# A change to a kernel

A Trainium2 kernel in raw Bass. Each change is traced through the code before it is run; then its result is given, and at the end why.

## The inputs

From the reference program:

~~~python
kernel_name = 'mk_gnn_preln_d2_gnn_r8_4cfd62'
~~~

The reference program's inputs, by name, type and shape:

~~~text
x: float32 [6250, 128]
src: int32 [200000]
dst: int32 [200000]
edge_attr_64: float32 [200000, 64]
edge_weight: float32 [200000]
L0_gnn_We1: float32 [64, 128]
L0_gnn_be1: float32 [128]
L0_gnn_We2: float32 [128, 128]
L0_gnn_be2: float32 [128]
L0_gnn_Wt: float32 [1, 128]
L0_gnn_bt: float32 [128]
L0_gnn_Wn1: float32 [256, 128]
L0_gnn_bn1: float32 [128]
L0_gnn_Wn2: float32 [128, 128]
L0_gnn_bn2: float32 [128]
L1_gnn_W1: float32 [128, 128]
L1_gnn_b1: float32 [128]
L1_gnn_W2: float32 [128, 128]
L1_gnn_b2: float32 [128]
~~~

## The kernel

This version passes the check below. Parts that the changes do not touch are left out, as marked.

~~~python
from contextlib import ExitStack
import concourse.bass as bass
from concourse import mybir
F32 = mybir.dt.float32
F32R = mybir.dt.float32r
BF16 = mybir.dt.bfloat16
F16 = mybir.dt.float16
I32 = mybir.dt.int32
ALU = mybir.AluOpType
ACT = mybir.ActivationFunctionType
AX = mybir.AxisListType
P = 128
D = 128
K_EDGE = 64
N_NODES = 6250
N_EDGES = 200000
EPS = 1e-5
NT = -(-N_NODES // P)
GT = 7
NG = NT // GT
N_PAD = NT * P
assert NG * GT == NT
TB = 4
BLK = TB * P
RING = 4
NPAIR = -(-N_EDGES // (2 * BLK * RING)) * RING
NBODY = NPAIR // RING
NB = 2 * NPAIR
NTILE = NB * TB
E_PAD = NTILE * P
W_LOG2 = 6
W = 1 << W_LOG2
ACC = N_PAD + W
NBP = 98
NBJ = NB // NBP
assert NBP * NBJ == NB
MAX_SWEEPS = N_PAD // W + 1
FULL_TILES = N_EDGES // P
TAIL = N_EDGES % P
assert TAIL in (0, 32, 64, 96)
CW = 10
CK = CW * NT
VT = 6
VH = VT // 2
CB = 5
NCB = 26
NWIN = CB * NCB
NH = NWIN // 2
C_NODES = NWIN * CW
assert CB > RING and NCB % 2 == 0 and CK <= 512 and NWIN % 2 == 0 and NH <= P and NCB < NBODY
ROUND = 1.5 * 2.0 ** 23
VISIT = 2048
MAX_VISITS = -(-NTILE // VT)
assert NTILE <= VISIT and VISIT * (MAX_VISITS + 1) < 2 ** 24
NP3 = 3
ZK = NP3 * NP3
def gnn_program(nc, x, ea, ew, src, src_tiles, dst_tiles, dst_blocks, We1, be1, We2, be2, Wt, bt, Wn1, bn1, Wn2, bn2,
                W1, b1, W2, b2, out):
    ctx = ExitStack()
    with ctx:
        def sb(name, shape, dt=F32):
            return ctx.enter_context(nc.sbuf_tensor(name, shape, dt))
        def sem(name):
            return ctx.enter_context(nc.semaphore(name))
        def dram(name, shape, dt=F32):
            return nc.dram_tensor(name, shape, dt, kind="Internal").ap()
        table0 = dram("table0", (N_PAD, D))
        table1 = dram("table1", (N_PAD, NP3 * D), BF16)
        ew_rows = dram("ew_rows", (ZK, E_PAD), BF16)
        base_d = dram("base_d", (NB,), I32)
        great_d = dram("great_d", (NB,), I32)
        tleast_d = dram("tleast_d", (NTILE,), I32)
        tgreat_d = dram("tgreat_d", (NTILE,), I32)
        win_d = dram("win_d", (NWIN,), I32)
        xs = sb("xs", [P, NT, D])
        nodes = sb("nodes", [P, NT, D])
        acc = sb("acc", [P, 2, ACC])
        stats = sb("stats", [P, NT, 6])
        mean = sb("mean", [P, NT])
        half = sb("half", [P, NT])
        var = sb("var", [P, NT])
        rstd = sb("rstd", [P, NT])
        shift = sb("shift", [P, NT])
        count_n = sb("count_n", [P, NT])
        we1 = sb("we1", [P, D])
        we2 = sb("we2", [P, D])
        wn1a = sb("wn1a", [P, D])
        wn1b = sb("wn1b", [P, D])
        wn2 = sb("wn2", [P, D])
        w1 = sb("w1", [P, D])
        w2 = sb("w2", [P, D])
        cols = sb("cols", [P, 4])
        be1_c, be2_c, bt_c, b1_c = (cols[:, i:i + 1] for i in range(4))
        bn1_r = sb("bn1_r", [P, D])
        bn2_r = sb("bn2_r", [P, D])
        b2_r = sb("b2_r", [P, D])
        wt_f = sb("wt_f", [ZK, D])
        wt_p = sb("wt_p", [ZK, NP3, D], BF16)
        wt9 = sb("wt9", [ZK, D], BF16)
        ones = sb("ones", [P, P], F32R)
        iota_s = sb("iota_s", [P, W])
        EC = E_PAD // P
        CROW = CB * CW
        HOT = VT * (P + CK) // 2
        sizes = [EC, NP3 * EC // 2, RING * BLK, RING * BLK, 2 * BLK]
        arena = sb("arena", [P, max(sum(sizes), 2 * (NTILE + VT) + 2 * NT * CROW + HOT)])
        cuts = [sum(sizes[:i]) for i in range(len(sizes) + 1)]
        ew_f, ew_p, ea_s, ew_s, hid = (arena[:, a:b] for a, b in zip(cuts, cuts[1:]))
        ew_p = ew_p.bitcast(BF16).rearrange("p (i c) -> p i c", i=NP3)
        ea_s = ea_s.rearrange("p (u c) -> p u c", u=RING)
# ... lines 111 to 115 left out
        src_t, rel_add = (arena[:, at + i * NTILE:at + (i + 1) * NTILE] for i in range(2))
        src_i = rel_add.bitcast(I32)
        c_sums = [arena[:, at + j * NT * CROW:at + (j + 1) * NT * CROW].rearrange("p (a n) -> p a n", a=NT) for j in (0, 1)]
        at += 2 * NT * CROW
        hot_src = arena[:, at:at + VT * P // 2].bitcast(BF16).rearrange("p (t c) -> p t c", t=VT)
        at += VT * P // 2
# ... lines 122 to 125 left out
        great = sb("great", [NBP, NBJ], I32)
        base_all = sb("base_all", [P, NB], I32)
        base_now = sb("base_now", [1, NB], I32)
        great_all = sb("great_all", [P, NB], I32)
        params = sb("params", [1, 4], I32)
        blk_up = sb("blk_up", [1, NB])
        tleast = sb("tleast", [NBP, NBJ, TB], I32)
        tgreat = sb("tgreat", [NBP, NBJ, TB], I32)
# ... lines 134 to 136 left out
        win_row = sb("win_row", [1, NWIN], I32)
        win_off = sb("win_off", [P, NWIN])
        iota_b = sb("iota_b", [P, P], F16)
        iota_k = sb("iota_k", [P, CK], F16)
        zeros = sb("zeros", [1, CK], BF16)
        rel = sb("rel", [P, NTILE])
        idx = sb("idx", [P, RING, 2 * TB], I32)
        RROW = RING * 2 * TB * D
        big = sb("big", [P, RROW * NP3 // 2])
        assert RROW * NP3 // 2 == RROW + 2 * TB * D + 2 * BLK
        rows = big[:, 0:RROW].rearrange("p (u q t d) -> p u q t d", u=RING, q=2, t=TB)
        msg_flat = big[:, RROW:RROW + 2 * TB * D]
        msg = msg_flat.rearrange("p (q t d) -> p q t d", q=2, t=TB)
        tw = big[:, RROW + 2 * TB * D:RROW + 2 * TB * D + 2 * BLK].rearrange("p (q c) -> p q c", q=2)
        rows1 = big[:, :].bitcast(BF16).rearrange("p (u q t i d) -> p u q t i d", u=RING, q=2, t=TB, i=NP3)
        parts = big[:, 0:2 * GT * D * NP3 // 2].bitcast(BF16).rearrange("p (s t i d) -> p s t i d", s=2, t=GT, i=NP3)
        left = big[:, GT * D * NP3:GT * D * NP3 + GT * D].rearrange("p (t d) -> p t d", t=GT)
        ef = sb("ef", [P, 2, BLK])
        half_at = RROW + 2 * TB * D - GT * D
        stages, stages2 = ([a[:, 0:GT * D].rearrange("p (t d) -> p t d", t=GT) for a in pair] for pair in (
            (big[:, RROW + 2 * TB * D:], big[:, half_at:]),
            (ef[:, :, :].rearrange("p q c -> p (q c)"), big[:, half_at - GT * D:])))
        assert NBJ * BLK + 2 * NB <= half_at - GT * D and GT * D * (NP3 + 1) <= RROW + 2 * TB * D
        dst_b = big[0:NBP, 0:NBJ * BLK].bitcast(I32).rearrange("p (j c) -> p j c", j=NBJ)
        cand_row, span_row = big[0:1, NBJ * BLK:NBJ * BLK + NB], big[0:1, NBJ * BLK + NB:NBJ * BLK + 2 * NB].bitcast(I32)
        acc_flat = acc[:, :, :].rearrange("p s n -> p (s n)")
        tleast_all, tgreat_all = (acc_flat[:, i * NTILE:(i + 1) * NTILE].bitcast(I32) for i in (0, 1))
        meets, firsts = (acc_flat[:, i * NTILE:(i + 1) * NTILE] for i in (2, 3))
        tile_up = ew_f
        assert 4 * NTILE <= 2 * ACC and NTILE == EC
        hot = sb("hot", [P, 2, TB, W], F32R)
        hot1 = sb("hot1", [P, 2, TB, W], BF16)
        BANK = 512
        ps = ctx.enter_context(nc.psum_tensor("ps", [P, 8 * BANK], F32))
# ... lines 171 to 178 left out
        p_cst = ps[:, 3 * BANK:3 * BANK + CROW]
        p_turn, p_prod = ([ps[:, q * BANK:q * BANK + GT * D].rearrange("p (t d) -> p t d", t=GT) for q in pair]
                          for pair in ((0, 4), (2, 6)))
        ident = sb("ident", [P, P])
        x_loaded = [sem(f"x_loaded{g}") for g in range(NG)]
        params_loaded = sem("params_loaded")
        dst_loaded = sem("dst_loaded")
        ew_loaded = sem("ew_loaded")
        consts_made = sem("consts_made")
        base_made = sem("base_made")
# ... lines 189 to 212 left out
        z_done = sem("z_done")
        hid_mm = sem("hid_mm")
        ef_mm = sem("ef_mm")
        pre_mm = sem("pre_mm")
        agg_mm = sem("agg_mm")
        tw_made = sem("tw_made")
        hid_made = sem("hid_made")
        ef_made = sem("ef_made")
        pre_made = sem("pre_made")
        msg_made = sem("msg_made")
        acc_added = sem("acc_added")
        hot_made = sem("hot_made")
        rel_made = sem("rel_made")
        rel1_made = sem("rel1_made")
        windows_moved = sem("windows_moved")
        x1_chain = sem("x1_chain")
        x1_stats = sem("x1_stats")
        out_chain = sem("out_chain")
        counts_moved = sem("counts_moved")
        acc_staged = sem("acc_staged")
        upd_mm = sem("upd_mm")
        x1_made = sem("x1_made")
        normed1 = sem("normed1")
        staged1 = sem("staged1")
        turned1 = sem("turned1")
        acc1_made = sem("acc1_made")
        idx1_loaded = [sem(f"idx1_loaded{u}") for u in range(RING)]
        gathered1 = [[sem(f"gathered1{u}{q}") for q in (0, 1)] for u in range(RING)]
        slot1_free = sem("slot1_free")
        hot1_made = sem("hot1_made")
        acc1_added = sem("acc1_added")
        tile_ends_loaded = sem("tile_ends_loaded")
        tile_up_made = sem("tile_up_made")
        win_made = sem("win_made")
        win_stored = sem("win_stored")
        win_loaded = sem("win_loaded")
        src_loaded = sem("src_loaded")
        c_hot = sem("c_hot")
        c_hot_free = sem("c_hot_free")
# ... lines 252 to 266 left out
        N_PARAMS = 16
        block = ctx.enter_context(nc.Block())
        def load_params(engine):
            return (engine.value_load(params[0:1, 0:1], min_val=1, max_val=MAX_SWEEPS),
                    engine.value_load(params[0:1, 1:2], min_val=0, max_val=NBODY - NCB - 1),
                    engine.value_load(params[0:1, 2:3], min_val=NCB + 1, max_val=MAX_SWEEPS * NBODY),
                    engine.value_load(params[0:1, 3:4], min_val=NCB + 1, max_val=NBODY))
        def body_at(start, b):
            return nc.s_assert_within(start + b, 0, NBODY - 1,
                                      skip_runtime_bounds_check_because="b ends at NBODY - start")
        def group(ap, g):
            return ap[:, bass.ds(g * GT, GT)]
        def acc_group(g, which=0):
            v = acc[:, which, 0:N_PAD].rearrange("f (p t) -> f t p", t=NT)
            return v[:, bass.ds(g * GT, GT), :]
        @block.sync
        def _(sp):
            for g in range(NG):
                sp.dma_start(xs[:, g * GT:(g + 1) * GT, :],
                             x[:, g * GT * D:(g + 1) * GT * D].rearrange("p (t d) -> p t d", d=D))\
                  .then_inc(x_loaded[g], 16)
                if g == 0:
                    sp.dma_start(dst_b, dst_blocks).then_inc(dst_loaded, 16)
                    sp.dma_start(dst_t[:, :], dst_tiles).then_inc(dst_loaded, 16)
            for to, of in ((wn1a, Wn1[0:D, :]), (wn1b, Wn1[D:2 * D, :]), (we2, We2), (wn2, Wn2), (w1, W1), (w2, W2)):
                sp.dma_start(to[:, :], of).then_inc(params_loaded, 16)
            for q in (0, 1):
                sp.dma_start(we1[q * K_EDGE:(q + 1) * K_EDGE, :], We1).then_inc(params_loaded, 16)
            with nc.allow_non_contiguous_dma(reason="four bias columns"):
                for i, b in enumerate((be1, be2, bt, b1)):
                    sp.dma_start(cols[:, i:i + 1], b.rearrange("(p a) -> p a", a=1)).then_inc(params_loaded, 16)
            for to, b in ((bn1_r, bn1), (bn2_r, bn2), (b2_r, b2)):
                sp.dma_start(to[:, :], b.rearrange("(a d) -> a d", a=1).to_broadcast([P, D])).then_inc(params_loaded, 16)
            sp.dma_start(wt_f[:, :], Wt.to_broadcast([ZK, D])).then_inc(params_loaded, 16)
            sp.dma_start(ew_f, ew).then_inc(ew_loaded, 16)
            sp.wait_ge(base_made, 2)
            sp.dma_start(base_d.rearrange("(p j) -> p j", j=NBJ), least[:, :]).then_inc(base_stored, 16)
            sp.dma_start(great_d.rearrange("(p j) -> p j", j=NBJ), great[:, :]).then_inc(base_stored, 16)
            sp.dma_start(tleast_d.rearrange("(p j) -> p j", p=NBP), tleast[:, :, :].rearrange("p j t -> p (j t)"))\
              .then_inc(base_stored, 16)
            sp.dma_start(tgreat_d.rearrange("(p j) -> p j", p=NBP), tgreat[:, :, :].rearrange("p j t -> p (j t)"))\
              .then_inc(base_stored, 16)
            sp.wait_ge(base_stored, 64)
            one_row = base_d.rearrange("(a n) -> a n", a=1)
            great_one = great_d.rearrange("(a n) -> a n", a=1)
            sp.dma_start(great_all[:, :], great_one.to_broadcast([P, NB])).then_inc(base_loaded, 16)
            sp.dma_start(base_all[:, :], one_row.to_broadcast([P, NB])).then_inc(base_loaded, 16)
            for to, of in ((tleast_all, tleast_d), (tgreat_all, tgreat_d)):
                sp.dma_start(to[0:NH, :], of.rearrange("(a n) -> a n", a=1).to_broadcast([NH, NTILE]))\
                  .then_inc(tile_ends_loaded, 16)
# ... lines 317 to 323 left out
            sp.wait_ge(sweeps_made, 1)
            sweeps, start, total, bodies = load_params(sp)
            t0 = table0.rearrange("(p t) d -> p t d", t=NT)
            with sp.Fori(0, NG) as g:
                sp.wait_ge(nodes_made, g + 1)
                sp.dma_start(t0[:, bass.ds(g * GT, GT), :], nodes[:, bass.ds(g * GT, GT), :]).then_inc(table0_stored, 16)
            sp.wait_ge(ew_stored, 16 * ZK)
            ew_v = ew_rows.rearrange("k (n q c) -> k n q c", q=2, c=BLK)
            with sp.Fori(0, sweeps) as s:
                with sp.Fori(0, NBODY) as b:
                    for u in range(RING):
                        pair = b * RING + u
                        sp.wait_ge(slot_free, s * NPAIR + b * RING + u + 1)
                        sp.dma_start(idx[:, u, :], src[bass.ds(pair, 1), :, :].rearrange("a p t -> p (a t)"))\
                          .then_inc(idx_loaded[u], 16)
                        sp.dma_start(ea_s[:, u, :], ea[bass.ds(pair, 1), :, :].rearrange("a p c -> p (a c)"))\
                          .then_inc(in_loaded[u], 16)
                        sp.dma_start(ew_s[:, u, :, :], ew_v[:, bass.ds(pair, 1), :, :].rearrange("k a q c -> k (a q) c"))\
                          .then_inc(in_loaded[u], 16)
            sp.wait_ge(win_made, 2)
            for h in (0, 1):
                sp.dma_start(win_d[h * NH:(h + 1) * NH].rearrange("(p a) -> p a", a=1), win_i[0:NH, h:h + 1])\
                  .then_inc(win_stored, 16)
            sp.wait_ge(win_stored, 32)
            sp.dma_start(win_row[:, :], win_d.rearrange("(a n) -> a n", a=1)).then_inc(win_loaded, 16)
            sp.wait_ge(acc_added, sweeps * NB)
            sp.dma_start(src_i, src_tiles).then_inc(src_loaded, 16)
            sp.dma_start(count_n[:, :], acc[0:1, 1, 0:N_PAD].rearrange("a (p t) -> a p t", t=NT)).then_inc(counts_moved, 16)
            t1 = table1.rearrange("(p t) d -> p t d", t=NT)
            for g in range(NG):
                sp.wait_ge(parts_made, g + 1)
                sp.dma_start(t1[:, g * GT:(g + 1) * GT, :], parts[:, g % 2].rearrange("p t i d -> p t (i d)"))\
                  .then_inc(table1_stored[g % 2], 16)
            body = sp.alloc_register("body")
            sp.reg_mov(body, 0)
            with sp.Fori(0, sweeps) as s:
                with sp.Fori(0, bodies) as b:
                    done = sp.snap(body, min_val=0, max_val=MAX_SWEEPS * NBODY)
                    for u in range(RING):
                        pair = body_at(start, b) * RING + u
                        sp.wait_ge(slot1_free, done * RING + u + 1)
                        sp.dma_start(idx[:, u, :], src[bass.ds(pair, 1), :, :].rearrange("a p t -> p (a t)"))\
                          .then_inc(idx1_loaded[u], 16)
                    sp.reg_add(body, body, 1)
            ov = out.rearrange("p (t d) -> p t d", d=D)
            with sp.Fori(0, NG) as g:
                sp.wait_ge(out_made, g + 1)
                sp.dma_start(ov[:, bass.ds(g * GT, GT), :], xs[:, bass.ds(g * GT, GT), :]).then_inc(out_stored, 16)
            sp.wait_ge(out_stored, 16 * NG)
        @block.gpsimd
        def _(pool):
            pool.memset(ident[:, :], 0.0).then_inc(consts_made, 1)
            pool.memset(ones[:, :].bitcast(F32), 1.0).then_inc(consts_made, 1)
            pool.iota(iota_s[:, :], pattern=[[1, W]], base=0, channel_multiplier=0,
                      allow_small_or_imprecise_dtypes=True).then_inc(consts_made, 1)
            for to, pattern, base, step in ((iota_b, [[1, P]], 0, 0), (iota_k, [[1, CK]], 0, 0),
                                            (blk_up, [[1, NB]], 1, 0),
                                            (win_low, [[0, 1]], 0, CW), (win_off, [[CK, NWIN]], 0, 0)):
                pool.iota(to[:, :], pattern=pattern, base=base, channel_multiplier=step,
                          allow_small_or_imprecise_dtypes=True).then_inc(consts_made, 1)
            pool.memset(zeros[:, :], 0.0).then_inc(consts_made, 1)
            pool.wait_ge(consts_made, 9)
            pool.affine_select(out=ident[:, :], in_=ident[:, :], compare_op=ALU.not_equal, fill=1.0,
                               base=0, pattern=[[-1, P]], channel_multiplier=1).then_inc(consts_made, 1)
            pool.wait_ge(ew_loaded, 16)
            pool.wait_ge(params_loaded, 16 * N_PARAMS)
            n = 0
            for whole, pieces in ((ew_f, ew_p), (wt_f[:, :], wt_p[:, :, :])):
                for i in range(NP3):
                    last = pool.tensor_copy(pieces[:, i, :], whole)
                    if i < NP3 - 1:
                        last.then_inc(pool_chain, 1)
                        pool.wait_ge(pool_chain, n + 1)
                        pool.tensor_tensor(whole, whole, pieces[:, i, :], ALU.subtract).then_inc(pool_chain, 1)
                        pool.wait_ge(pool_chain, n + 2)
                        n += 2
                last.then_inc(ew_split, 1)
            pool.wait_ge(ew_split, 2)
            pool.iota(tile_up, pattern=[[1, NTILE]], base=1, channel_multiplier=0,
                      allow_small_or_imprecise_dtypes=True).then_inc(tile_up_made, 1)
            pool.wait_ge(sweeps_made, 1)
            sweeps, start, total, bodies = load_params(pool)
            def gathers(table, to, loaded, free, landed, times):
                with pool.Fori(0, times) as b:
                    for u in range(RING):
                        pool.wait_ge(free, b * RING + u + 1)
                        pool.wait_ge(loaded[u], b * 16 + 16)
                        pool.sem_inc(pairs_begun, 1)
                        for q in (0, 1):
                            for t in range(TB):
                                at = q * TB + t
                                pool.indirect_dma_start(
                                    to(u, q, t), None, table,
                                    bass.IndirectOffsetOnAxis(ap=idx[:, u, at:at + 1], axis=0))\
                                    .then_inc(landed[u][q], 16)
            pool.wait_ge(table0_stored, 16 * NG)
            gathers(table0, lambda u, q, t: rows[:, u, q, t, :], idx_loaded, slot_free, gathered, sweeps * NBODY)
            for g in range(NG):
                pool.wait_ge(normed1, g + 1)
                if g >= 2:
                    pool.wait_ge(turned1, g - 1)
                pool.tensor_copy((stages2[0], stages[0])[g % 2], nodes[:, g * GT:(g + 1) * GT, :]).then_inc(staged1, 1)
            for s in (0, 1):
                pool.wait_ge(table1_stored[s], 16 * ((NG + 1 - s) // 2))
            gathers(table1, lambda u, q, t: rows1[:, u, q, t].rearrange("p i d -> p (i d)"), idx1_loaded, slot1_free, gathered1, total)
        @block.scalar
        def _(act):
            def root(which):
                act.wait_ge(var_made, which)
                act.activation(var[:, :], var[:, :], ACT.Sqrt).then_inc(root_made, 1)
            root(1)
            act.wait_ge(stats_made, 1)
            for g in range(NG):
# ... lines 437 to 439 left out
                for t in range(g * GT, (g + 1) * GT):
                    i = act.activation(stages[g % 2][:, t - g * GT, :], xs[:, t, :], ACT.Relu,
                                       bias=shift[:, t:t + 1], scale=rstd[:, t:t + 1])
                i.then_inc(normed, 1)
            act.wait_ge(sweeps_made, 1)
            sweeps, start, total, bodies = load_params(act)
            def sigmoid(q, n):
                act.wait_ge(z_done, n)
                act.activation(tw[:, q, :], p_z, ACT.Sigmoid, bias=bt_c).then_inc(tw_made, 1)
            def hidden(q, n):
                act.wait_ge(hid_mm, n)
                act.activation(hid[:, q, :], p_hid[q], ACT.Relu, bias=be1_c).then_inc(hid_made, 1)
            def message(q, n):
                act.wait_ge(pre_made, n)
                m = msg[:, q, :, :].rearrange("p t d -> p (t d)")
                act.activation(m, m, ACT.Relu).then_inc(msg_made, 1)
            def pair_step(b, u, first):
                n = b * (2 * RING) + 2 * u
                if not first:
                    act.wait_ge(ef_made, n)
                sigmoid(0, n + 1)
                hidden(0, n + 1)
                if not first:
                    message(0, n - 1)
                hidden(1, n + 2)
                if not first:
                    message(1, n)
                sigmoid(1, n + 2)
            act.wait_ge(params_loaded, 16 * N_PARAMS)
            for u in range(RING):
                pair_step(0, u, u == 0)
            with act.Fori(1, sweeps * NBODY) as b:
                for u in range(RING):
                    pair_step(b, u, False)
            message(0, sweeps * NB)
            message(1, sweeps * NB)
            act.wait_ge(acc_added, sweeps * NB)
            for g in range(NG):
                if g >= 2:
                    act.wait_ge(upd_mm, g - 1)
                act.activation(stages[g % 2], acc_group(g), ACT.Copy).then_inc(acc_staged, 1)
            root(2)
            act.wait_ge(stats_made, 2)
            for g in range(NG):
                for u in range(GT):
                    t = g * GT + u
                    i = act.activation(nodes[:, t, :],
                                       xs[:, t, :], ACT.Relu,
                                       bias=shift[:, t:t + 1], scale=rstd[:, t:t + 1])
                i.then_inc(normed1, 1)
                act.wait_ge(normed1, g + 1)
                if g >= 2:
                    act.wait_ge(table1_stored[g % 2], 16 * (g // 2))
                act.activation(parts[:, g % 2, :, 0, :], nodes[:, g * GT:(g + 1) * GT, :], ACT.Copy).then_inc(parts_first, 1)
            def move_windows(k, half, windows):
                for i in windows:
                    act.wait_ge(c_built, k * CB + i + 1)
                    act.activation(c_sums[half].rearrange("p a (i n) -> p i n a", i=CB)[:, i, :, :],
                                   p_c[(half * CB + i) % 2].rearrange("p (n a) -> p n a", a=NT), ACT.Copy).then_inc(c_moved, 1)
            def move_rows(batches):
                act.wait_ge(c_done, batches + 1)
                act.activation(c_rows[:, :], p_cs, ACT.Copy).then_inc(c_staged, 1)
            move_windows(0, 0, range(CB))
            with act.Fori(0, (NCB - 2) // 2) as kk:
# ... lines 504 to 514 left out
            for g in range(NG):
                act.wait_ge(hid2_mm, g + 1)
                if g >= 2:
                    act.wait_ge(out_mm, g - 1)
                act.activation(stages[g % 2], p_turn[g % 2], ACT.Relu, bias=b1_c).then_inc(hid2_made, 1)
        @block.tensor
        def _(pe):
            pe.wait_ge(consts_made, 10)
            pe.wait_ge(params_loaded, 16 * N_PARAMS)
            for g in range(NG + 1):
                if g < NG:
# ... lines 526 to 528 left out
                    for u in range(GT):
                        i = pe.transpose(p_turn[g % 2][:, u, :], stages[g % 2][:, u, :], ident[:, :])
                    i.then_inc(turned, 1)
                m = g - 1
                if m >= 0:
# ... lines 534 to 536 left out
                    for u in range(GT):
                        i = pe.matmul(p_prod[m % 2][:, u, :], stages2[m % 2][:, u, :], wn1a[:, :], start=True, stop=True)
                    i.then_inc(prod_made, 1)
            pe.wait_ge(sweeps_made, 1)
            sweeps, start, total, bodies = load_params(pe)
            hot_f = hot[:, :, :, :].bitcast(F32)
            def weight_product(u, q):
                pe.matmul(p_z, wt9[:, :], ew_s[:, u, q, :], start=True, stop=True).then_inc(z_done, 1)
            def hidden_product(u, q):
                k = slice(q * K_EDGE, (q + 1) * K_EDGE)
                pe.matmul(p_hid[q], we1[k, :], ea_s[k, u, :], start=True, stop=True).then_inc(hid_mm, 1)
            def edge_product(q, n):
                pe.wait_ge(hid_made, n)
                pe.matmul(p_ef[q], we2[:, :], hid[:, q, :], start=True, stop=True).then_inc(ef_mm, 1)
            def message_product(q, n):
                pe.wait_ge(ef_made, n)
                for t in range(TB):
                    i = pe.matmul(p_pre[q][:, t * D:(t + 1) * D], ef[:, q, t * P:(t + 1) * P], wn1b[:, :],
                                  start=True, stop=True)
                i.then_inc(pre_mm, 1)
            def aggregate(n):
                pe.wait_ge(msg_made, n)
                pe.wait_ge(hot_made, n)
                for q in (0, 1):
                    for t in range(TB):
                        pe.matmul(p_agg[:, q, 0, :], msg[:, q, t, :], hot_f[:, q, t, :],
                                  start=(t == 0), stop=(t == TB - 1))
                    for t in range(TB):
                        i = pe.matmul(p_agg[0:1, q, 1, :], ones[:, 0:1], hot[:, q, t, :],
                                      start=(t == 0), stop=(t == TB - 1))
                i.then_inc(agg_mm, 1)
            def pair_step(b, u, first):
                n = b * (2 * RING) + 2 * u
                pe.wait_ge(in_loaded[u], b * 32 + 32)
                weight_product(u, 0)
                hidden_product(u, 0)
                hidden_product(u, 1)
                edge_product(0, n + 1)
                pe.wait_ge(tw_made, n + 1)
                weight_product(u, 1)
                edge_product(1, n + 2)
                if not first:
                    aggregate(n)
                message_product(0, n + 1)
                message_product(1, n + 2)
            pe.wait_ge(wt_placed, 16 * NP3)
            pe.wait_ge(nodes_made, NG)
            for u in range(RING):
                pair_step(0, u, u == 0)
            with pe.Fori(1, sweeps * NBODY) as b:
                for u in range(RING):
                    pair_step(b, u, False)
            aggregate(sweeps * NB)
            for g in range(NG):
                pe.wait_ge(acc_staged, g + 1)
                if g >= 2:
                    pe.wait_ge(x1_made, g - 1)
                for u in range(GT):
                    i = pe.matmul(p_prod[g % 2][:, u, :], stages[g % 2][:, u, :], wn2[:, :], start=True, stop=True)
                i.then_inc(upd_mm, 1)
            for g in range(NG):
                pe.wait_ge(staged1, g + 1)
                if g >= 2:
                    pe.wait_ge(acc1_made, g - 1)
                for u in range(GT):
                    i = pe.transpose(p_turn[g % 2][:, u, :], (stages2[0], stages[0])[g % 2][:, u, :], ident[:, :])
                i.then_inc(turned1, 1)
            pe.wait_ge(acc1_made, NG)
            pe.sem_inc(slot1_free, RING)
            pe.sem_inc(c_done, 1)
            pe.sem_inc(c_staged, 1)
            def sum_rows(b, u):
                n = b * (2 * RING) + 2 * u
                pe.wait_ge(hot1_made, n + 2)
                for q in (0, 1):
                    pe.wait_ge(gathered1[u][q], b * (16 * TB) + 16 * TB)
                    for t in range(TB):
                        for p in range(NP3):
                            i = pe.matmul(p_agg[:, q, 0, :], rows1[:, u, q, t, p, :], hot1[:, q, t, :],
                                          start=(t == 0 and p == 0), stop=(t == TB - 1 and p == NP3 - 1))
                i.then_inc(slot1_free, 1)
            seen = pe.alloc_register("seen")
            pe.reg_mov(seen, 0)
            def count_window(k, half, i):
                entry = pe.value_load(win_row[0:1, bass.ds(k + i * NCB, 1)], min_val=0, max_val=VISIT * (MAX_VISITS + 1) - 1)
                visits = nc.s_assert_within(entry // VISIT, 1, MAX_VISITS, skip_runtime_bounds_check_because="the entry's form")
                pe.wait_ge(c_moved, k * CB + i + 1)
                pe.matmul(p_c[(half * CB + i) % 2], zeros[:, 0:P], zeros[:, :], start=True, stop=False, skip_group_check=True)
                with pe.Fori(0, visits):
                    used = pe.snap(seen, min_val=0, max_val=NWIN * MAX_VISITS * 2)
                    for h in (0, 1):
                        pe.wait_ge(c_hot, used + (h + 1))
                        for t in range(h * VH, h * VH + VH):
                            m = pe.matmul(p_c[(half * CB + i) % 2], hot_src[:, t, :], hot_key[:, t, :], start=False, stop=True,
                                          skip_group_check=True)
                        m.then_inc(c_hot_free, 1)
                    pe.reg_add(seen, seen, 2)
                pe.matmul(p_c[(half * CB + i) % 2], zeros[:, 0:P], zeros[:, :], start=False, stop=True, skip_group_check=True)\
                  .then_inc(c_built, 1)
            cuts = [NT * i // (CB - 1) for i in range(CB)]
            def row_sums(batches, half, i):
                if i == 0:
                    pe.wait_ge(c_moved, batches * CB + 2)
                    pe.wait_ge(c_staged, batches)
                for a in range(cuts[i], cuts[i + 1]):
                    m = pe.matmul(p_cs, c_sums[half][:, a, :], nodes[:, a, :], start=(a == 0), stop=(a == NT - 1))
                if i == CB - 2:
                    m.then_inc(c_done, 1)
            def turn_rows(batches):
                pe.wait_ge(c_staged, batches + 1)
                pe.wait_ge(c_added, batches)
                pe.sem_inc(turns_begun, 1)
                pe.transpose(p_cst, c_rows[:, :], ident[0:CROW, 0:CROW]).then_inc(c_turned, 1)
            pe.wait_ge(win_loaded, 16)
            pe.wait_ge(normed1, NG)
            def batch(k, half, first):
                for i in range(CB):
                    if i < RING:
                        sum_rows(k, i)
                    if i == CB - 1 and not first:
                        turn_rows(k)
                    count_window(k, half, i)
                    if i < CB - 1 and not first:
                        row_sums(k, 1 - half, i)
            batch(0, 0, True)
            with pe.Fori(0, (NCB - 2) // 2) as kk:
                for j in (0, 1):
                    batch(kk * 2 + (1 + j), (1 + j) % 2, False)
            batch(NCB - 1, (NCB - 1) % 2, False)
            for i in range(CB - 1):
# ... lines 667 to 689 left out
        def _(dve):
            step = [0]
            def chain(instruction):
                step[0] += 1
                return instruction.then_inc(dve_chain, 1)
            def settle():
                dve.wait_ge(dve_chain, step[0])
# ... lines 697 to 705 left out
            def layer_norm_scales(which):
# ... lines 707 to 723 left out
                dve.scalar_tensor_tensor(out=shift[:, :], in0=mean[:, :], scalar=-1.0, in1=rstd[:, :],
                                         op0=ALU.mult, op1=ALU.mult).then_inc(stats_made, 1)
            for g in range(NG):
                dve.wait_ge(x_loaded[g], 16)
# ... lines 728 to 751 left out
            settle()
            dve.tensor_tensor(params[:, 2:3], params[:, 3:4], params[:, 0:1], ALU.mult).then_inc(sweeps_made, 1)
            dve.wait_ge(params_loaded, 16 * N_PARAMS)
            bn1_g = bn1_r[:, :].rearrange("p (a d) -> p a d", a=1).to_broadcast([P, GT, D])
            for g in range(NG + 1):
                if g < NG:
                    x_g = xs[:, g * GT:(g + 1) * GT, :]
                    dve.wait_ge(normed, g + 1)
                    dve.tensor_tensor(x_g, x_g, stages[g % 2], ALU.add).then_inc(xh_made, 1)
                    dve.wait_ge(turned, g + 1)
                    if g >= 2:
# ... lines 763 to 773 left out
            def first_windows():
                chain(dve.tensor_copy(base_now[:, :], base_all[0:1, :]))
                chain(dve.tensor_tensor(rel[:, :].rearrange("p (n t) -> p n t", t=TB),
                                        dst_t[:, :].rearrange("p (n t) -> p n t", t=TB),
                                        base_all[:, :].rearrange("p (n a) -> p n a", a=1).to_broadcast([P, NB, TB]),
                                        ALU.subtract))
                settle()
                chain(dve.memset(rel[:, FULL_TILES + (TAIL > 0):NTILE], -float(2 * N_PAD)))
                if TAIL:
                    chain(dve.memset(rel[TAIL:P, FULL_TILES:FULL_TILES + 1], -float(2 * N_PAD)))
                settle()
            def next_windows(done, n):
                dve.tensor_scalar(rel[:, :], rel[:, :], float(W), None, ALU.subtract).then_inc(done, 1)
                dve.tensor_scalar(base_now[:, :], base_now[:, :], W, N_PAD, ALU.add, ALU.min).then_inc(done, 1)
                dve.wait_ge(done, n * 2 + 2)
                dve.sem_inc(windows_moved, 1)
            iota_t = p_iota.rearrange("p (a w) -> p a w", a=1).to_broadcast([P, TB, W])
            def one_hot(to, b, u, q):
                at = b * (RING * 2 * TB) + (2 * u + q) * TB
                r = rel[:, bass.ds(at, TB)].rearrange("p (t a) -> p t a", a=1).to_broadcast([P, TB, W])
                return dve.tensor_tensor(to[:, q, :, :], iota_t, r, ALU.is_equal)
# ... lines 795 to 800 left out
            for h in (0, 1):
# ... lines 802 to 806 left out
                chain(dve.scalar_tensor_tensor(out=meets[w, :], in0=tgreat_all[w, :], scalar=low, in1=meets[w, :],
                                               op0=ALU.is_ge, op1=ALU.mult))
                settle()
                chain(dve.scalar_tensor_tensor(out=firsts[w, :], in0=tile_up[w, :], scalar=-float(NTILE + 1), in1=meets[w, :],
                                               op0=ALU.add, op1=ALU.mult))
                settle()
                chain(dve.tensor_reduce(first, firsts[w, :], AX.X, ALU.min))
                chain(dve.tensor_tensor(meets[w, :], meets[w, :], tile_up[w, :], ALU.mult))
                settle()
                chain(dve.tensor_reduce(last, meets[w, :], AX.X, ALU.max))
# ... lines 817 to 821 left out
                settle()
                chain(dve.tensor_scalar(n, n, 1.0 / VT, 0.5 - 0.5 / VT, ALU.mult, ALU.add))
                settle()
                chain(dve.tensor_scalar(n, n, ROUND, None, ALU.add))
                settle()
                chain(dve.tensor_scalar(n, n, ROUND, None, ALU.subtract))
                settle()
                chain(dve.tensor_scalar(n, n, 1.0, float(VISIT), ALU.max, ALU.mult))
                settle()
                dve.tensor_tensor(win_i[w, h:h + 1], n, first, ALU.add).then_inc(win_made, 1)
            chain(dve.memset(acc_flat[:, 0:4 * NTILE], 0.0))
            chain(dve.memset(p_agg, 0.0))
            def window_base(blk):
                return dve.value_load(base_now[0:1, bass.ds(blk, 1)], min_val=0, max_val=N_PAD)
            def add_sums(total, blk, pairs):
                starts = [window_base(blk + q) for q in (0, 1)]
                dve.wait_ge(agg_mm, pairs)
                for q, at in enumerate(starts):
                    to = acc[:, :, bass.ds(at, W)]
                    dve.wait_ge(acc_added, total + q)
                    dve.tensor_tensor(to, p_agg[:, q, :, :], to, ALU.add).then_inc(acc_added, 1)
            def pair_step(s, b, u, first):
                total = s * NB + b * (2 * RING) + 2 * u
                for q in (0, 1):
                    dve.wait_ge(ef_mm, total + q + 1)
                    dve.wait_ge(tw_made, total + q + 1)
                    dve.scalar_tensor_tensor(out=ef[:, q, :], in0=p_ef[q], scalar=be2_c, in1=tw[:, q, :],
                                             op0=ALU.add, op1=ALU.mult).then_inc(ef_made, 1)
                if not first:
                    add_sums(total - 2, b * (2 * RING) + 2 * u - 2, s * NPAIR + b * RING + u)
                for q in (0, 1):
                    one_hot(hot, b, u, q).then_inc(hot_made, 1)
                for q in (0, 1):
                    dve.wait_ge(pre_mm, total + q + 1)
                    dve.wait_ge(gathered[u][q], (s * NBODY + b) * (16 * TB) + 16 * TB)
                    dve.tensor_tensor(msg[:, q, :, :].rearrange("p t d -> p (t d)"), p_pre[q],
                                      rows[:, u, q, :, :].rearrange("p t d -> p (t d)"), ALU.add)\
                       .then_inc(pre_made, 1)
                dve.wait_ge(pre_made, total + 2)
                dve.sem_inc(slot_free, 1)
            with dve.Fori(0, sweeps) as s:
                for u in range(RING):
                    pair_step(s, 0, u, u == 0)
                with dve.Fori(1, NBODY) as b:
                    for u in range(RING):
                        pair_step(s, b, u, False)
                add_sums(s * NB + NB - 2, NB - 2, s * NPAIR + NPAIR)
                dve.wait_ge(acc_added, s * NB + NB)
                next_windows(rel_made, s)
            dve.wait_ge(counts_moved, 16)
            def add_bias(g):
                for t in range(g * GT, (g + 1) * GT):
                    i = dve.scalar_tensor_tensor(out=xs[:, t, :], in0=bn2_r[:, :], scalar=count_n[:, t:t + 1],
                                                 in1=xs[:, t, :], op0=ALU.mult, op1=ALU.add)
                i.then_inc(x1_chain, 1)
            add_bias(0)
            for g in range(NG):
                x_g = xs[:, g * GT:(g + 1) * GT, :]
                dve.wait_ge(upd_mm, g + 1)
                dve.wait_ge(x1_chain, g + 1)
                dve.tensor_tensor(x_g, x_g, p_prod[g % 2], ALU.add).then_inc(x1_made, 1)
                if g < NG - 1:
                    add_bias(g + 1)
                dve.wait_ge(x1_made, g + 1)
                for t in range(g * GT, (g + 1) * GT):
                    i = dve.bn_stats(stats[:, t, :], xs[:, t, :])
                i.then_inc(x1_stats, 1)
            dve.wait_ge(x1_stats, NG)
            layer_norm_scales(2)
            for g in range(NG):
                dve.wait_ge(parts_first, g + 1)
                if g:
                    dve.wait_ge(parts_made, g)
                dve.tensor_tensor(left, nodes[:, g * GT:(g + 1) * GT, :], parts[:, g % 2, :, 0, :], ALU.subtract)\
                   .then_inc(parts_chain, 1)
                dve.wait_ge(parts_chain, 2 * g + 1)
                dve.tensor_copy(parts[:, g % 2, :, 1, :], left).then_inc(parts_chain, 1)
                dve.wait_ge(parts_chain, 2 * g + 2)
                dve.tensor_tensor(parts[:, g % 2, :, 2, :], left, parts[:, g % 2, :, 1, :], ALU.subtract)\
                   .then_inc(parts_made, 1)
                dve.wait_ge(turned1, g + 1)
                dve.tensor_copy(acc_group(g), p_turn[g % 2]).then_inc(acc1_made, 1)
            first_windows()
            chain(dve.tensor_copy(p_iota, iota_s[:, :]))
            settle()
            dve.wait_ge(acc1_made, NG)
            def add_sums1(batches, total, blk, pairs):
                starts = [window_base(blk + q) for q in (0, 1)]
                dve.wait_ge(c_added, batches)
                dve.wait_ge(slot1_free, pairs + RING)
                for q, at in enumerate(starts):
                    to = acc[:, 0, bass.ds(at, W)]
                    dve.wait_ge(acc1_added, total + q)
                    dve.tensor_tensor(to, p_agg[:, q, 0, :], to, ALU.add).then_inc(acc1_added, 1)
            def pair_hots(b, u):
                for q in (0, 1):
                    one_hot(hot1, b, u, q).then_inc(hot1_made, 1)
            def pair_sums(n, b, u, batches):
                add_sums1(batches, n * (2 * RING) + 2 * u, b * (2 * RING) + 2 * u, n * RING + u + 1)
            dve.wait_ge(src_loaded, 16)
            chain(dve.tensor_scalar(src_b, src_i, 1.0 / NT, 0.5 / NT - 0.5, ALU.mult, ALU.add))
            settle()
            chain(dve.tensor_scalar(src_b, src_b, ROUND, None, ALU.add))
            settle()
            chain(dve.tensor_scalar(src_b, src_b, ROUND, None, ALU.subtract))
            settle()
            chain(dve.scalar_tensor_tensor(out=src_t, in0=src_b, scalar=-float(NT), in1=src_i,
                                           op0=ALU.mult, op1=ALU.add))
            settle()
            chain(dve.scalar_tensor_tensor(out=key, in0=dst_t[:, :], scalar=float(NT), in1=src_t,
                                           op0=ALU.mult, op1=ALU.add))
            settle()
            chain(dve.tensor_scalar(rel_add, dst_t[:, :], float(C_NODES), -float(2 * N_PAD), ALU.is_lt, ALU.mult))
            settle()
            chain(dve.tensor_tensor(rel[:, :], rel[:, :], rel_add, ALU.add))
# ... lines 937 to 968 left out
            def add_rows(batches):
                dve.wait_ge(c_turned, batches)
                to = acc_c[:, bass.ds(batches - 1, 1), :, :].rearrange("p a i n -> p (a i) n")
                dve.tensor_tensor(to, p_cst.rearrange("p (i n) -> p i n", i=CB), to, ALU.add).then_inc(c_added, 1)
            def batch(k, first):
                at = body_at(start, k)
                for i in range(CB):
                    if i < RING:
                        pair_hots(at, i)
                    window_hots(k, i)
                    if i < RING:
                        pair_sums(k, at, i, 1 if first else k)
                if not first:
                    dve.wait_ge(acc1_added, k * (2 * RING) + 2 * RING)
                    add_rows(k)
# ... lines 984 to 1006 left out
            for g in range(NG):
                x_g, y = xs[:, g * GT:(g + 1) * GT, :], stages2[g % 2]
                dve.wait_ge(out_mm, g + 1)
                dve.tensor_tensor(y, p_prod[g % 2], b2_g, ALU.add).then_inc(out_chain, 1)
                dve.wait_ge(out_chain, g + 1)
                dve.scalar_tensor_tensor(out=x_g, in0=y, scalar=0.0, in1=x_g, op0=ALU.max, op1=ALU.add)\
                   .then_inc(out_made, 1)
def kernel(x, src, dst, edge_attr_64, edge_weight, **w):
# ... lines 1015 to 1017 left out
    x, src, dst, ea, ew = (np.asarray(a) for a in (x, src, dst, edge_attr_64, edge_weight))
# ... lines 1019 to 1027 left out
        "src_tiles": src.reshape(NTILE, P).T,
# ... lines 1029 to 1038 left out
    args = {k: nc.dram_tensor(f"in_{k}", a.shape, mybir.dt.from_np(a.dtype), kind="ExternalInput").ap()
            for k, a in arrays.items()}
    out = nc.dram_tensor("out", (P, NT * D), F32, kind="ExternalOutput").ap()
# ... lines 1042 to 1045 left out
~~~

## The check

Each version is built for the chip and then run in the instruction-level simulator with its race detector on. The run must end, and the outputs must be finite and agree with the reference within bounds. A version can fail by a data race, a semaphore race, a deadlock, NaN or inf, wrong values, a read of memory that it has not written, or a refusal by the build. The simulator fills memory that was never written with NaN and refuses most reads of bytes that still belong to an earlier tile.

## Change 1, to the kernel above

~~~diff
--- before.py
+++ after.py
@@ -81,7 +81,6 @@
         var = sb("var", [P, NT])
         rstd = sb("rstd", [P, NT])
         shift = sb("shift", [P, NT])
-        count_n = sb("count_n", [P, NT])
         we1 = sb("we1", [P, D])
         we2 = sb("we2", [P, D])
         wn1a = sb("wn1a", [P, D])
@@ -149,6 +148,7 @@
         msg = msg_flat.rearrange("p (q t d) -> p q t d", q=2, t=TB)
         tw = big[:, RROW + 2 * TB * D:RROW + 2 * TB * D + 2 * BLK].rearrange("p (q c) -> p q c", q=2)
         rows1 = big[:, :].bitcast(BF16).rearrange("p (u q t i d) -> p u q t i d", u=RING, q=2, t=TB, i=NP3)
+        counts = [big[0:1, s * GT * D:(s + 1) * GT * D].rearrange("p (t d) -> p t d", t=GT) for s in (0, 1)]
         parts = big[:, 0:2 * GT * D * NP3 // 2].bitcast(BF16).rearrange("p (s t i d) -> p s t i d", s=2, t=GT, i=NP3)
         left = big[:, GT * D * NP3:GT * D * NP3 + GT * D].rearrange("p (t d) -> p t d", t=GT)
         ef = sb("ef", [P, 2, BLK])
@@ -225,10 +225,8 @@
         rel_made = sem("rel_made")
         rel1_made = sem("rel1_made")
         windows_moved = sem("windows_moved")
-        x1_chain = sem("x1_chain")
         x1_stats = sem("x1_stats")
         out_chain = sem("out_chain")
-        counts_moved = sem("counts_moved")
         acc_staged = sem("acc_staged")
         upd_mm = sem("upd_mm")
         x1_made = sem("x1_made")
@@ -287,6 +285,7 @@
                   .then_inc(x_loaded[g], 16)
                 if g == 0:
                     sp.dma_start(dst_b, dst_blocks).then_inc(dst_loaded, 16)
+                    sp.dma_start(ew_f, ew).then_inc(ew_loaded, 16)
                     sp.dma_start(dst_t[:, :], dst_tiles).then_inc(dst_loaded, 16)
             for to, of in ((wn1a, Wn1[0:D, :]), (wn1b, Wn1[D:2 * D, :]), (we2, We2), (wn2, Wn2), (w1, W1), (w2, W2)):
                 sp.dma_start(to[:, :], of).then_inc(params_loaded, 16)
@@ -298,7 +297,6 @@
             for to, b in ((bn1_r, bn1), (bn2_r, bn2), (b2_r, b2)):
                 sp.dma_start(to[:, :], b.rearrange("(a d) -> a d", a=1).to_broadcast([P, D])).then_inc(params_loaded, 16)
             sp.dma_start(wt_f[:, :], Wt.to_broadcast([ZK, D])).then_inc(params_loaded, 16)
-            sp.dma_start(ew_f, ew).then_inc(ew_loaded, 16)
             sp.wait_ge(base_made, 2)
             sp.dma_start(base_d.rearrange("(p j) -> p j", j=NBJ), least[:, :]).then_inc(base_stored, 16)
             sp.dma_start(great_d.rearrange("(p j) -> p j", j=NBJ), great[:, :]).then_inc(base_stored, 16)
@@ -346,9 +344,6 @@
                   .then_inc(win_stored, 16)
             sp.wait_ge(win_stored, 32)
             sp.dma_start(win_row[:, :], win_d.rearrange("(a n) -> a n", a=1)).then_inc(win_loaded, 16)
-            sp.wait_ge(acc_added, sweeps * NB)
-            sp.dma_start(src_i, src_tiles).then_inc(src_loaded, 16)
-            sp.dma_start(count_n[:, :], acc[0:1, 1, 0:N_PAD].rearrange("a (p t) -> a p t", t=NT)).then_inc(counts_moved, 16)
             t1 = table1.rearrange("(p t) d -> p t d", t=NT)
             for g in range(NG):
                 sp.wait_ge(parts_made, g + 1)
@@ -386,9 +381,10 @@
             pool.affine_select(out=ident[:, :], in_=ident[:, :], compare_op=ALU.not_equal, fill=1.0,
                                base=0, pattern=[[-1, P]], channel_multiplier=1).then_inc(consts_made, 1)
             pool.wait_ge(ew_loaded, 16)
-            pool.wait_ge(params_loaded, 16 * N_PARAMS)
             n = 0
             for whole, pieces in ((ew_f, ew_p), (wt_f[:, :], wt_p[:, :, :])):
+                if n:
+                    pool.wait_ge(params_loaded, 16 * N_PARAMS)
                 for i in range(NP3):
                     last = pool.tensor_copy(pieces[:, i, :], whole)
                     if i < NP3 - 1:
@@ -477,6 +473,7 @@
             for g in range(NG):
                 if g >= 2:
                     act.wait_ge(upd_mm, g - 1)
+                act.activation(counts[g % 2], acc_group(g, 1)[0:1], ACT.Copy).then_inc(acc_staged, 1)
                 act.activation(stages[g % 2], acc_group(g), ACT.Copy).then_inc(acc_staged, 1)
             root(2)
             act.wait_ge(stats_made, 2)
@@ -588,11 +585,12 @@
                     pair_step(b, u, False)
             aggregate(sweeps * NB)
             for g in range(NG):
-                pe.wait_ge(acc_staged, g + 1)
+                pe.wait_ge(acc_staged, 2 * g + 2)
                 if g >= 2:
                     pe.wait_ge(x1_made, g - 1)
                 for u in range(GT):
-                    i = pe.matmul(p_prod[g % 2][:, u, :], stages[g % 2][:, u, :], wn2[:, :], start=True, stop=True)
+                    pe.matmul(p_prod[g % 2][:, u, :], stages[g % 2][:, u, :], wn2[:, :], start=True, stop=False)
+                    i = pe.matmul(p_prod[g % 2][:, u, :], counts[g % 2][:, u, :], bn2_r[0:1, :], start=False, stop=True)
                 i.then_inc(upd_mm, 1)
             for g in range(NG):
                 pe.wait_ge(staged1, g + 1)
@@ -868,20 +866,10 @@
                 add_sums(s * NB + NB - 2, NB - 2, s * NPAIR + NPAIR)
                 dve.wait_ge(acc_added, s * NB + NB)
                 next_windows(rel_made, s)
-            dve.wait_ge(counts_moved, 16)
-            def add_bias(g):
-                for t in range(g * GT, (g + 1) * GT):
-                    i = dve.scalar_tensor_tensor(out=xs[:, t, :], in0=bn2_r[:, :], scalar=count_n[:, t:t + 1],
-                                                 in1=xs[:, t, :], op0=ALU.mult, op1=ALU.add)
-                i.then_inc(x1_chain, 1)
-            add_bias(0)
             for g in range(NG):
                 x_g = xs[:, g * GT:(g + 1) * GT, :]
                 dve.wait_ge(upd_mm, g + 1)
-                dve.wait_ge(x1_chain, g + 1)
                 dve.tensor_tensor(x_g, x_g, p_prod[g % 2], ALU.add).then_inc(x1_made, 1)
-                if g < NG - 1:
-                    add_bias(g + 1)
                 dve.wait_ge(x1_made, g + 1)
                 for t in range(g * GT, (g + 1) * GT):
                     i = dve.bn_stats(stats[:, t, :], xs[:, t, :])
~~~

### Trace

1. The diff, hunk by hunk.
   - The SBUF tensor `count_n` goes.
   - `counts` is added: two [1, 7, 128] views of `big` on partition 0, columns 0..895 and 896..1791.
   - Semaphores `x1_chain` and `counts_moved` go.
   - On sync, the load of `ew_f` moves up behind `dst_b` for g == 0.
   - On sync, three lines go after the `win_row` load: `sp.wait_ge(acc_added, sweeps * NB)`, the load `src_i` <- `src_tiles` with `src_loaded` +16, and the `count_n` DMA with `counts_moved` +16.
   - On gpsimd, the wait on `params_loaded` moves to the second trip of the split loop.
   - On scalar, a Copy of acc half 1, partition 0, into `counts[g % 2]` is added, with `acc_staged` +1.
   - On tensor, the wait becomes `2 * g + 2`, and a K=1 matmul with `bn2_r[0:1, :]` joins each group in `p_prod`.
   - On vector, `add_bias` and its waits go.

2. Moved load of `ew_f`. Who else holds these bytes at that time? `ew_f` is arena columns 0..EC-1. In the old order no wait stood between the g == 0 loads and this load, so it could already be in flight as early as the rest. The readers wait with `pool.wait_ge(ew_loaded, 16)`, and `ew_loaded` still has a single increment of 16. The move changes only the issue position.

3. The moved params wait. First trip: whole = `ew_f`, n = 0, so `if n:` is false. The loop over NP3 = 3 pieces adds 2 for i = 0 and 2 for i = 1, which leaves n = 4. Second trip: n = 4 is true, and the wait for 16 * 16 = 256 stands before the first read of `wt_f`. The `ew_f` trip reads nothing from the parameters. `pool_chain` reaches 4 and then 8, and the numbering is unchanged.

4. `counts` bytes. Could a gather or a message still use `big[0:1, 0:1792]`? These columns are slot 0 of `rows` (8 * 128 = 1024 columns) and part of slot 1. Scalar issues `act.wait_ge(acc_added, sweeps * NB)` before the loop. The last `add_sums` comes after every `msg` addition that read `rows`, and each of those waited for its gather. So the old rows have landed and been consumed. `stages[0]` starts at RROW + 2 * TB * D = 9216 and `stages[1]` is in `ef`, so neither meets `counts`.

5. The next writers of those bytes are `parts`, written first by scalar after `act.wait_ge(stats_made, 2)` and then by vector behind `parts_first`. That count follows `x1_stats`, which follows every `upd_mm`, which the count matmuls raise last in each group. All reads of `counts` are finished by then.

6. Reuse of a `counts` half. g = 0 writes half 0 and g = 1 writes half 1. At g = 2 scalar first waits `upd_mm >= 1`, whose increment sits on the last count matmul of g = 0. At g = 6, the last since NT = 49 and NG = 7, the wait is 5, whose increment is that of g = 4, the group that last read half 0. The wait covers both copies, since it stands before both.

7. `acc_staged` arithmetic. Each g adds two increments from one in-order engine: 2, 4, ..., 14. Tensor waits 2, 4, ..., 14. The value 2g + 2 needs both copies of group g, so neither operand is read early.

8. Shapes and legality. `acc_group(g, 1)` is [128, 7, 128] with t outer and p inner, and `[0:1]` leaves [1, 7, 128], matching `counts`. The lhsT is [1, 128] and the rhs [1, 128], both fp32 from partition 0 of SBUF, giving [128, 128] out. Element [p, d] gets count(p, t) * bn2(d), which is the value `add_bias` added. The count row was accumulated by `to = acc[:, :, bass.ds(at, W)]` from `p_agg[0:1, q, 1, :]`, and acc was first set to zero.

9. PSUM group. For each u the pair is start=True, then start=False into the same 128 columns. Does the start of u = 1 harm u = 0 in the same bank? The Trainium skill's PSUM page states that the first flag clears the bank's written bits, not its data. u = 0's group is already complete, so only its bits are lost and nothing adds to it later. The sums stay right.

10. Vector side after `add_bias` goes. In this loop `xs` is now written only by the addition after `dve.wait_ge(upd_mm, g + 1)`, and `bn_stats` waits `x1_made >= g + 1`. The `counts_moved` wait went with its only increment, and the `x1_chain` waits went with their increments. Those two semaphores leave nothing hanging in the printed lines.

11. The third removed pairing: `src_loaded`. The removed sync text carried `sp.dma_start(src_i, src_tiles).then_inc(src_loaded, 16)`. Does any line put it back? The added lines are the `counts` view, the early `ew_f` load, the pool wait, the scalar copy and the tensor changes. None loads `src_tiles`, and none touches `src_loaded`. The hunk offsets agree: -2 before this hunk, -5 after it, so nothing was inserted between.

12. Is the wait removed as well? Vector still has, after `first_windows()`, `dve.wait_ge(src_loaded, 16)`, followed by `dve.tensor_scalar(src_b, src_i, ...)`. Could a left-out line supply the 16? The load replaced bytes of the arena that the first phase uses, and a second producer for a wait of 16 would have let the old wait be met by a different DMA than the one it guards. The printed producer was the only one shown, and the diff adds none. The value therefore stays 0.

13. Following it on. Vector reaches this wait after `dve.wait_ge(acc1_made, NG)`, which is satisfied, and stops there with `src_loaded` = 0. It never produces `hot1_made`. Tensor's `sum_rows(0, 0)` waits `hot1_made >= 2` and stops. Scalar's `move_windows` waits `c_built >= 1`, which tensor cannot give. `out_made` never comes, so sync ends stuck too. The loss is independent of timing and of the data.

14. The removed sync wait on `acc_added` also went. Its remaining neighbour, the table1 store, waits `parts_made >= g + 1`, which comes after all aggregation, so no early store follows.

15. Weighing. The count rewrite is sound in bytes, semaphores and PSUM, and no read of `src_i` is reached without data, because the wait blocks first. The certain fault is the lost load of `src_tiles`: vector waits for 16 on a semaphore that nothing raises. The forecast is a hang at the start of the second sweep phase, on every schedule.

Verdict before the run: it deadlocks (chance of passing: 3 in 100).

### Result

The version deadlocked.

~~~text
DeadlockException: Deadlock detected!
simulate(): machine quiescent with 20 timeline(s) still parked — deadlock:
  core 0 I-1033: parked on SemWait { wait: SyncWait { sync_type: semaphore, id: 198, ant_name: Some("c_built"), wait_mode: sem_ge_imm, wait_value: Some(1), wait_reg: None }, receive_overhead_ns: 8 }
  core 0 I-1822: parked on SemWait { wait: SyncWait { sync_type: semaphore, id: 187, ant_name: Some("hot1_made"), wait_mode: sem_ge_imm, wait_value: Some(2), wait_reg: None }, receive_overhead_ns: 12 }
  core 0 I-4518: parked on SemWait { wait: SyncWait { sync_type: semaphore, id: 194, ant_name: Some("src_loaded"), wait_mode: sem_ge_imm, wait_value: Some(16), wait_reg: None }, receive_overhead_ns: 7 }
[cut]
~~~

## Trying a fix

Steps 11 to 13 found this fault. In the cut message, I-4518 is `src_loaded` at 16, I-1822 is `hot1_made` at 2 and I-1033 is `c_built` at 1. The `src_tiles` load must return, behind its `acc_added` wait, because its arena bytes served the first phase.

~~~diff
--- before.py
+++ after.py
@@ -345,4 +345,6 @@
             sp.wait_ge(win_stored, 32)
             sp.dma_start(win_row[:, :], win_d.rearrange("(a n) -> a n", a=1)).then_inc(win_loaded, 16)
+            sp.wait_ge(acc_added, sweeps * NB)
+            sp.dma_start(src_i, src_tiles).then_inc(src_loaded, 16)
             t1 = table1.rearrange("(p t) d -> p t d", t=NT)
             for g in range(NG):
~~~

One DMA again gives `src_loaded` its 16, so vector can go on to `hot1_made`. The `acc_added` wait is reached by the first phase alone and closes no cycle. No memory is added, and `count_n` stays out. What was hidden behind the hang is the value check of the count products; the paired flags, the `2 * g + 2` wait and the `upd_mm` reuse wait appear sound, so a pass is likely. Chance of passing: 93 in 100.

The patched version passed the check.

The run confirms that the patch cures the fault: the program ends, with outputs within bounds in the simulator; it was not run on a chip. The restored pair is as in the passing kernel. The count matmuls, the earlier `ew_f` load and the moved wait all stay, and no run tested those hunks alone. That "its arena bytes served the first phase" rests on left-out lines that place `src_i`, so it is only likely.

## Why change 1 failed

A wait for a value above the one its semaphore holds needs an increment, a rule that the code carries by itself. The skill's hang page lists unsatisfiable semaphore waits as a cause of hangs, so a chip would likely hang too; no chip run is shown.

Before the change, the deleted DMA both raised the semaphore and filled `src_i`, and the sync wait before it held the load until the first phase had ended.

The trace in hindsight. The forecast before the first run was right, and step 11 decided it.

Step 4 is false twice. "`stages[0]` starts at RROW + 2 * TB * D = 9216": RROW is 4 * 2 * 4 * 128 = 4096, and 4096 + 1024 = 5120. "`stages[1]` is in `ef`": it is `big[:, half_at:]`, from 5120 - 896 = 4224; `ef` holds `stages2[0]`. Columns 0 to 1791 of `counts` stay clear of both.

Step 13 gives the wrong reason for sync's stop. Sync never gets as far as its `out_made` wait: `slot1_free` stays at the RING = 4 that tensor adds before `sum_rows`, so sync stops in its second body, at `sp.wait_ge(slot1_free, done * RING + u + 1)` waiting for 5. This does not change the cause.

Step 12 leaned on the unprinted lines holding no second producer; the deadlock settles that.

To carry over. When a change deletes a block of DMAs because one of them became useless, list every semaphore each deleted line raises and look for a surviving wait on it, as well as surviving readers of the loaded bytes.
